# A change to a kernel

A Trainium2 kernel in raw Bass. Each change is traced through the code before it is run; then its result is given, and at the end why.

## The inputs

The reference program's inputs, by name, type and shape:

~~~text
x: float32 [8, 112, 256]
ctx_768: float32 [8, 375, 192]
g_xattn: float32 [1]
g_ffn: float32 [1]
L0_xattn_Wq: float32 [256, 256]
L0_xattn_bq: float32 [256]
L0_xattn_Wk: float32 [192, 256]
L0_xattn_bk: float32 [256]
L0_xattn_Wv: float32 [192, 256]
L0_xattn_bv: float32 [256]
L0_xattn_Wo: float32 [256, 256]
L0_xattn_bo: float32 [256]
L0_ffn_wg: float32 [256, 8]
L0_ffn_W: float32 [8, 256, 256]
L0_ffn_b: float32 [8, 256]
~~~

## The kernel

This version passes the check below. Parts that the changes do not touch are left out, as marked.

~~~python
from contextlib import ExitStack
import numpy as np
import concourse.bass as bass
from concourse import mybir
F32 = mybir.dt.float32
BF16 = mybir.dt.bfloat16
I32 = mybir.dt.int32
ALU = mybir.AluOpType
ACT = mybir.ActivationFunctionType
AX = mybir.AxisListType
B, NQ, D = 8, 112, 256
NK, DC = 375, 192
H, HD = 16, 16
E, CAP = 8, 112
SLOTS = E * CAP
EPS = 1e-5
SCALE = HD ** -0.5
KC = DC // 2
NCH = 3
CK = NK // NCH
G = H // 4
UNITS = G * NCH
HALF = UNITS // 2
KQ = NK + NQ
APART = 8
K_PART = (0, 0, 0, 1, 1, 2)
Q_PART = (0, 1, 2, 0, 1, 0)
NPROD = len(K_PART)
MAXROW = 128 - 2
LAID = 16 * 2 * NPROD
TWO_ONES = float(np.array([0x3F803F80], np.uint32).view(np.float32)[0])
FAR = 4096
RING = 3
ROW = 2 * D + 2
GATE, TOKEN, X1 = D, D + 1, D + 2
HEADS = ((0, 1), (2,), (3, 4), (5, 6), (7,), (8, 9), (10,), (11, 12), (13,), (14, 15), (), ())
LATE_HEADS = ((0, 1), (2, 3), (4, 5), (6, 7), (8, 9), (10,), (11, 12), (13,), (14, 15), (), (), ())
K_AT, Q_AT, V_AT = (0, 1), (2, 3), (7, 8, 9)
PV_AT, WO_AT, X2T_AT, LOGITS_AT, MAX_AT = (0, 6), 4, 0, 3, 11
HI_AT, MID_AT, VE_AT, X2E_AT = (4, 4), (6, 6), (9, 10), 1
LATE_PV_AT, LATE_TURN_AT, LATE_WO_AT, LATE_ADD_AT = (4, 7), (8, 9), 11, 11
LAST_SPLIT_AT, LAST_MAX_AT, LAST_X2T_AT, LAST_LOGITS_AT = (3, 8), (4, 9), 3, 4
TOP_AT, EXP_AT, PLACES_AT, GATES_AT = 3, 4, 5, 5
REST_AT, TURN_AT, SUMS_AT, SCALE_AT, BACK_AT, ADD_AT, STAT_AT, SPLIT_AT = (5, 5), 1, 2, 2, 3, 6, (7, 7), 9
UNIT = tuple((n,) for n in range(UNITS))
TWO_UNITS = tuple((2 * n, 2 * n + 1) if n < HALF else () for n in range(UNITS))
LAST = B - 1
FIRST_OF_LAST = ((), (), (), (), (), (), (), (0,), (1,), (2, 3), (4,), (5,))
ROUTED = ((0, 6), (6, 7), (7, 8))
SENT = B - 1
def heads_in(t, n):
    return (HEADS if t + 2 < B else LATE_HEADS)[n]
def units_in(t, n):
    return (UNIT if t + 2 < B else TWO_UNITS)[n]
def build(nc, x, ctxT, gx, gf, wq, bq, wk, wv, wo, bo, wg, wT, be, out):
    slots = nc.dram_tensor("slots", (SLOTS, ROW), F32).ap()
    out_rows = out.rearrange("b n d -> (b n) d")
    with ExitStack() as stack:
        def sb(name, shape, dt=F32):
            return stack.enter_context(nc.sbuf_tensor(name, shape, dt))
        def ps(name, shape):
            return stack.enter_context(nc.psum_tensor(name, shape, F32))
        def sem(name):
            return stack.enter_context(nc.semaphore(name))
        wq_sb = sb("wq_sb", [128, 2, D])
        bq_rows = sb("bq_rows", [128, D], BF16)
        ones_b = sb("ones_b", [128, NQ], BF16)
        wk_sb = sb("wk_sb", [128, 2, D])
        wv_sb = sb("wv_sb", [128, 2, D])
        wo_sb = sb("wo_sb", [128, 2, D])
        bo_sb = sb("bo_sb", [NQ, D])
        tbo = sb("tbo", [NQ, D])
        wg_sb = sb("wg_sb", [128, 2, E])
        wT_sb = sb("wT_sb", [128, E, 2, D])
        be_sb = sb("be_sb", [NQ, E, D])
        gate_sb = sb("gate_sb", [NQ, 2])
        tanh_sb = sb("tanh_sb", [NQ, 2])
        ident = sb("ident", [128, 128])
        ident_b = sb("ident_b", [NQ, NQ], BF16)
        half = sb("half", [NQ, B])
        before = sb("before", [NQ, NQ], BF16)
        every = sb("every", [NQ, NQ], BF16)
        expert_no = sb("expert_no", [NQ, B, E])
        x_sb = sb("x_sb", [NQ, B, D])
        rows = sb("rows", [NQ, B, ROW])
        ctx_sb = sb("ctx_sb", [128, RING, 2, NK])
        st1 = sb("st1", [NQ, B, 6])
        mv1 = sb("mv1", [NQ, B, 2])
        ve1 = sb("ve1", [NQ, B])
        rs1 = sb("rs1", [NQ, B])
        xn = sb("xn", [NQ, B, D])
        xnT = sb("xnT", [128, B + 1, 2, NQ])
        parts_k = sb("parts_k", [128, 2, 3, 2, NK], BF16)
        parts_q = sb("parts_q", [128, 2, 3, 2, NQ], BF16)
        rest_k = sb("rest_k", [128, 2, NK])
        rest_q = sb("rest_q", [128, 2, NQ])
        k6_flat = sb("k6", [128, RING, H * NK], BF16)
        k6 = k6_flat[:, :, :].rearrange("p r (h n) -> p r h n", n=NK)
        q6_flat = sb("q6", [128, RING, H * NQ], BF16)
        q6 = q6_flat[:, :, :].rearrange("p r (h n) -> p r h n", n=NQ)
        v_sb = sb("v_sb", [128, RING, NCH, H, 32])
        nmax = sb("nmax", [NQ, H])
        mparts = sb("mparts", [NQ, 2, H], BF16)
        mrows = sb("mrows", [2 * H, NQ], BF16)
        last_mrows = sb("last_mrows", [H, 2, NQ], BF16)
        prob = sb("prob", [128, UNITS, 4 * NQ])
# ... lines 107 to 138 left out
        s_x = sem("first_x_loaded")
        s_x12 = sem("x_1_2_loaded")
        s_xrest = sem("x_rest_loaded")
        s_gate = sem("gates_loaded")
        s_tanh = sem("tanh_ready")
        s_wk = sem("wk_loaded")
        s_wk2 = sem("wk_for_odd_heads_loaded")
# ... lines 146 to 161 left out
        s_xnT = sem("xnT_in_psum")
        s_xnTe = sem("xnT_ready")
        s_kq = sem("kq_in_psum")
        s_hi = sem("kq_hi_ready")
# ... lines 166 to 229 left out
        def keys_of(b):
            return 2 * b + 2
        def queries_of(b):
            return 2 * b + 3 if b else 2
        def order_of(b):
            return tuple(range(0, H, 2)) + tuple(range(1, H, 2)) if b == 0 else tuple(range(H))
        def k_psum(b):
            return pj[:, :, 0:NK]
        def q_psum(b):
            if b == 0:
                return st[1][:, 0:2 * NQ].rearrange("p (m n) -> p m n", m=2)
            return pj[:, :, NK:KQ]
        def v_psum01(b):
            return (sc[0][0:CK, :] if b == 0 else pj[0:CK, 0, :]).rearrange(
                "p (c h d) -> p c h d", c=2, h=H)
        def v_psum2(b):
            return (sc[1][0:CK, 0:D] if b == 0 else pj[0:CK, 1, 0:D]).rearrange("p (h d) -> p h d", h=H)
        XN_TURNS = (((0, 1), st[0]), ((1, 3), misc), ((3, 5), st[0]), ((5, 7), st[1]), ((7, 8), misc))
        def logits_at(lo, hi):
            return misc[0:NQ, 448 + lo * E:448 + hi * E]
        def places_at(lo, hi):
            return misc[0:NQ, 256:256 + (hi - lo) * E]
        turned_max = misc[0:2 * H, 256:256 + NQ]
        dense_banks = (st[0], st[1], pv, sc[0])
        block = stack.enter_context(nc.Block())
        @block.sync
        def _(sp):
            ctx_b = ctxT.rearrange("c p b n -> p b c n")
            def load_ctx(b):
                sp.dma_start(ctx_sb[0:KC, b % RING, :, :], ctx_b[:, b, :, :])\
                  .then_inc(s_ctx[b % RING], 16)
            def lay_keys(b, part):
                for j in range(NPROD):
                    if K_PART[j] == part:
                        sp.dma_start(k6[j:128:APART, b % RING, :, :], parts_k[:, b % 2, part, :, :])\
                          .then_inc(s_laid[b % RING], 16)
            def lay_queries(b, part):
                for j in range(NPROD):
                    if Q_PART[j] == part:
                        sp.dma_start(q6[j:128:APART, b % RING, :, :], parts_q[:, b % 2, part, :, :])\
                          .then_inc(s_laid[b % RING], 16)
            def lay(b):
                for part, ready in enumerate((s_hi, s_mid, s_lo)):
                    ahead = 3 if ready is s_lo else 0
                    sp.wait_ge(ready, keys_of(b) - ahead)
                    lay_keys(b, part)
                    sp.wait_ge(ready, queries_of(b) - ahead)
                    lay_queries(b, part)
            def load_expert(e):
                sp.dma_start(wT_sb[:, e, :, :], wT[e].rearrange("c p f -> p c f")).then_inc(s_wT, 16)
# ... lines 280 to 284 left out
            load_ctx(1)
            sp.dma_start(x_sb[:, 1:3, :], x.rearrange("b p d -> p b d")[:, 1:3, :]).then_inc(s_x12, 16)
            sp.dma_start(x_sb[:, 3:B, :], x.rearrange("b p d -> p b d")[:, 3:B, :]).then_inc(s_xrest, 16)
            sp.wait_ge(s_pad, 2)
            def lay_first_keys(m, laid):
                for part, ready in enumerate((s_hi, s_mid, s_lo0)):
                    sp.wait_ge(ready, 1 + 2 * m)
                    for j in range(NPROD):
                        if K_PART[j] == part:
                            sp.dma_start(k6[j:128:APART, 0, m:H:2, :], parts_k[:, 0, part, m, :])\
                              .then_inc(laid, 16)
# ... lines 296 to 302 left out
            for n, g in enumerate((gx, gf)):
                sp.dma_start(gate_sb[:, n:n + 1], g.partition_broadcast(NQ)).then_inc(s_gate, 16)
            sp.dma_start(bo_sb[:, :], bo.partition_broadcast(NQ)).then_inc(s_bo, 16)
            sp.wait_ge(s_pad, 4)
# ... lines 307 to 310 left out
            for t in range(B + 1):
# ... lines 312 to 317 left out
                if t < LAST:
                    sp.wait_ge(s_mrows, t + 1)
                    sp.dma_start(q6[MAXROW:128, t % RING, :, :], mrows[:, :]).then_inc(s_mrow, 16)
                if 1 <= t and t + 2 < B:
                    sp.wait_ge(s_st, UNITS * t)
                    lay(t + 2)
# ... lines 324 to 352 left out
        def _(pe):
            def turn_xn(n):
                (lo, hi), bank = XN_TURNS[n]
                pe.wait_ge(s_xn, hi)
                for b in range(lo, hi):
                    for c in range(2):
                        at = (2 * (b - lo) + c) * NQ
                        mm = pe.transpose(bank[:, at:at + NQ], xn[:, b, c * 128:(c + 1) * 128],
                                          ident[0:NQ, 0:NQ])
                mm.then_inc(s_xnT, 1)
            def project_k(b, m):
                if m == 0:
                    pe.wait_ge(s_ctx[b % RING], 16 * (b // RING + 1))
                    if b >= 1:
                        pe.wait_ge(s_rest, 2 * b + 1)
                        pe.wait_ge(s_ve, 2 * (b - 1))
                for c in range(2):
                    mm = pe.matmul(pj[:, m, 0:NK], wk_sb[:, c, m * 128:(m + 1) * 128],
                                   ctx_sb[:, b % RING, c, :], start=(c == 0), stop=(c == 1))
                if b == 0:
                    mm.then_inc(s_kq, 1)
            def project_q(b, m):
                cols = slice(m * 128, (m + 1) * 128)
                at = q_psum(b)[:, m, :]
                for c in range(2):
                    pe.matmul(at, wq_sb[:, c, cols], xnT[:, b, c, :], start=(c == 0), stop=False)
                if b < 2:
                    mm = pe.matmul(at, bq_sb[0:1, cols], ones_row, start=False, stop=True)
                else:
                    mm = pe.matmul(at, bq_rows[:, cols], ones_b[:, :], start=False, stop=True)
                if m == 1:
                    mm.then_inc(s_kq, 1)
            def project_v(b, n):
                at = v_psum01(b)[:, n, :, :] if n < 2 else v_psum2(b)
                for c in range(2):
                    mm = pe.matmul(at.rearrange("p h d -> p (h d)"),
                                   ctx_sb[:, b % RING, c, n * CK:(n + 1) * CK], wv_sb[:, c, :],
                                   start=(c == 0), stop=(c == 1))
                if n >= 1:
                    mm.then_inc(s_v, 1)
            def scores(b, i):
                h = order_of(b)[i]
                if i == 0:
                    pe.wait_ge(s_laid[b % RING], LAID * (b // RING + 1))
                if h == 1 and b == 0:
                    pe.wait_ge(s_odd, 16 * NPROD)
                if 16 * b + i >= 2:
                    pe.wait_ge(s_max, 16 * b + i - 1)
                pe.matmul(sc[i % 2][0:NQ, 0:NK], q6[0:MAXROW, b % RING, h, :], k6[0:MAXROW, b % RING, h, :],
                          start=True, stop=True).then_inc(s_sc, 1)
            def turn_max(b):
                pe.wait_ge(s_mp, b + 1)
                if b >= 2:
                    pe.wait_ge(s_x1, b - 1)
                pe.matmul(turned_max, mparts[:, :, :].rearrange("p j h -> p (j h)"),
                          ident_b[:, :], start=True, stop=True).then_inc(s_mT, 1)
            def turn_last_max(part):
                pe.wait_ge(s_mp, LAST + part + 1)
                if part == 0:
                    pe.wait_ge(s_ve, 2 * B)
                pe.matmul(pj[0:H, part, 0:NQ], last_parts[:, part, :, :].rearrange("p j h -> p (j h)"),
                          ident_b[:, :], start=True, stop=True).then_inc(s_mT, 1)
            def scores_T(b, n):
                g, c = divmod(n, NCH)
                if n == 0:
                    pe.wait_ge(s_mrow, 16 * (b + 1))
                if b == LAST and n == HALF:
                    pe.wait_ge(s_mrow, 16 * (b + 2))
                if UNITS * b + n >= 2:
# ... lines 422 to 428 left out
            def probs_v(b, n):
                g, c = divmod(n, NCH)
                pe.wait_ge(s_p, UNITS * b + n + 1)
                if n == 0:
                    pe.wait_ge(s_ve, 2 * b + 2)
                    if b == 0:
                        pe.wait_ge(s_vones, 1)
                    else:
                        pe.wait_ge(s_pvT, b)
                for j in range(4):
                    mm = pe.matmul(pv[32 * j:32 * j + 32, g * NQ:(g + 1) * NQ],
                                   v_sb[0:CK, b % RING, c, 4 * g + j, :],
                                   prob[0:CK, n, j * NQ:(j + 1) * NQ],
                                   start=(c == 0), stop=(c == NCH - 1), tile_position=(0, 32 * j))
                if n % HALF == HALF - 1:
                    mm.then_inc(s_pv, 1)
            def half_of_probs_v(b, part):
                for n in range(part * HALF, (part + 1) * HALF):
                    probs_v(b, n)
            def through_wo(b):
                pe.wait_ge(s_on, b + 1)
                for g in range(2):
                    mm = pe.matmul(misc[0:NQ, 0:D], onorm[:, g, :], wo_sb[:, g, :],
                                   start=(g == 0), stop=(g == 1))
                mm.then_inc(s_op, 1)
            def turn_xn2(b):
                pe.wait_ge(s_xn2, b + 1)
                for c in range(2):
                    mm = pe.transpose(misc[:, c * NQ:(c + 1) * NQ],
                                      rows[:, b, c * 128:(c + 1) * 128], ident[0:NQ, 0:NQ])
                mm.then_inc(s_x2T, 1)
            def logits(b):
                pe.wait_ge(s_x2Te, b + 1)
                for c in range(2):
                    mm = pe.matmul(logits_at(b, b + 1), x2T[:, b, c, :], wg_sb[:, c, :],
                                   start=(c == 0), stop=(c == 1))
                mm.then_inc(s_lg, 1)
            def places(n):
                lo, hi = ROUTED[n]
                pe.wait_ge(s_mask, n + 1)
                at = places_at(lo, hi)
                for b in range(hi - 1):
                    own_from = max(lo, b + 1)
                    pe.matmul(at[:, (own_from - lo) * E:], every[:, :],
                              maskb[:, b:b + 1, :].to_broadcast([NQ, hi - own_from, E]),
                              start=(b == 0), stop=False, skip_group_check=True)
                pe.matmul(at, before[:, :], maskb[:, lo:hi, :], start=False, stop=True,
                          skip_group_check=True).then_inc(s_place, 1)
            pe.wait_ge(s_wk, 16)
            pe.wait_ge(s_dconst, 1)
            project_k(0, 0)
            pe.wait_ge(s_ident, 1)
            turn_xn(0)
            pe.wait_ge(s_wq, 32)
            pe.wait_ge(s_xnTe, 1)
            project_q(0, 0)
            project_q(0, 1)
            pe.wait_ge(s_wk2, 16)
            project_k(0, 1)
            pe.wait_ge(s_wv, 16)
            for n in range(NCH):
                project_v(0, n)
            pe.wait_ge(s_cones, 2)
            project_k(1, 0)
            project_k(1, 1)
            turn_xn(1)
            pe.wait_ge(s_xnTe, 2)
            project_q(1, 0)
            project_q(1, 1)
            pe.wait_ge(s_ve, 2)
            for t in range(B):
                if t == 1:
                    pe.wait_ge(s_wo, 16)
                    pe.wait_ge(s_wg, 16)
                for n in range(UNITS):
                    heads = heads_in(t, n)
                    for h in heads[0:1]:
                        scores(t, h)
                    if t + 2 < B:
                        for m in range(2):
                            if n == K_AT[m]:
                                project_k(t + 2, m)
                        if n == Q_AT[0]:
                            if t == 0:
                                pe.wait_ge(s_bq, 1)
                                turn_xn(2)
                                turn_xn(3)
                            if t == 1:
                                turn_xn(4)
                                pe.wait_ge(s_xnTe, len(XN_TURNS) - 1)
                            if t == 5:
                                pe.wait_ge(s_xnTe, len(XN_TURNS))
                        for m in range(2):
                            if n == Q_AT[m]:
                                project_q(t + 2, m)
                    if 2 <= t < LAST and n == WO_AT:
                        through_wo(t - 2)
                    if t + 1 < B:
                        if n == V_AT[0]:
                            pe.wait_ge(s_rest, min(2 * t + 7, 2 * B + 1))
                            pe.wait_ge(s_ve, 2 * t + 2)
                        for c in range(NCH):
                            if n == V_AT[c]:
                                project_v(t + 1, c)
                    for h in heads[1:]:
                        scores(t, h)
                    if n == PV_AT[0] and 2 <= t < LAST:
                        half_of_probs_v(t - 2, 1)
                    if 1 <= t < 6 and n == PV_AT[1]:
                        half_of_probs_v(t - 1, 0)
                    if t >= 1:
                        for u in units_in(t, n):
                            scores_T(t - 1, u)
                    if t == LAST:
                        for u in FIRST_OF_LAST[n]:
                            scores_T(LAST, u)
                    if 3 <= t and n == X2T_AT:
                        pe.wait_ge(s_mrows, t)
                        if t == LAST:
                            pe.wait_ge(s_x1, LAST - 1)
                        turn_xn2(t - 3)
                    if 3 <= t and n == LOGITS_AT:
                        logits(t - 3)
                    if t < LAST and n == MAX_AT:
                        turn_max(t)
                    if t >= 6:
                        for part in range(2):
                            if n == LATE_PV_AT[part]:
                                half_of_probs_v(t - 1, part)
                        if n == LATE_WO_AT:
                            if t == LAST:
                                pe.wait_ge(s_slot, 1)
                            else:
                                pe.wait_ge(s_mrows, t + 1)
                            through_wo(t - 1)
                    if t == LAST:
                        if n == LAST_X2T_AT:
                            turn_xn2(LAST - 2)
                        if n == LAST_LOGITS_AT:
                            logits(LAST - 2)
                        if n == PLACES_AT:
                            pe.wait_ge(s_tri, 2)
                            places(0)
                        for part in range(2):
                            if n == LAST_MAX_AT[part]:
                                turn_last_max(part)
            turn_xn2(LAST - 1)
            for u in range(HALF, UNITS):
                scores_T(LAST, u)
                if u == HALF:
                    half_of_probs_v(LAST, 0)
                if u == HALF + 1:
                    logits(LAST - 1)
                if u == HALF + 4:
                    places(1)
            half_of_probs_v(LAST, 1)
            def turn_expert(e):
                pe.wait_ge(s_xin[e], 16)
                if e >= 2:
                    pe.wait_ge(s_xinTe, e - 1)
                for c in range(2):
                    mm = pe.transpose(sc[e % 2][:, c * CAP:(c + 1) * CAP],
                                      xin[:, e, c * 128:(c + 1) * 128], ident[0:CAP, 0:CAP])
                mm.then_inc(s_xinT, 1)
            def product(e):
                pe.wait_ge(s_xinTe, e + 1)
                if e >= 2:
                    pe.wait_ge(s_res, e - 1)
                for c in range(2):
                    mm = pe.matmul(pj[0:CAP, e % 2, 0:D], xinT[e][:, c, :], wT_sb[:, e, c, :],
                                   start=(c == 0), stop=(c == 1))
                mm.then_inc(s_y, 1)
            def dense(n):
                for c in range(2):
                    mm = pe.matmul(dense_banks[n][0:NQ, :], x2T[:, B - 1, c, :],
                                   wT_sb[:, 2 * n:2 * n + 2, c, :], start=(c == 0), stop=(c == 1))
                mm.then_inc(s_dense, 1)
# ... lines 606 to 636 left out
        def _(act):
            act.dma_start(x_sb[:, 0, :], x[0, :, :]).then_inc(s_x, 16)
            act.dma_start(wq_sb[:, :, :], wq.rearrange("c p n -> p c n")).then_inc(s_wq, 16)
            act.dma_start(bq_sb, bq[0, :].partition_broadcast(3)).then_inc(s_wq, 16)
            def leave(dst, src, signal):
                nc.scalar.activation(dst, src, ACT.Copy).then_inc(signal, 1)
            def leave_xnT(n):
                (lo, hi), bank = XN_TURNS[n]
                act.wait_ge(s_xnT, n + 1)
                leave(xnT[:, lo:hi, :, :].rearrange("p b c n -> p (b c n)"),
                      bank[:, 0:2 * (hi - lo) * NQ], s_xnTe)
            def leave_hi_k(b):
                act.wait_ge(s_kq, 3 + b)
                if b >= 2:
                    act.wait_ge(s_laid[(b - 2) % RING], LAID * ((b - 2) // RING + 1))
                leave(parts_k[:, b % 2, 0, :, :], k_psum(b), s_hi)
            def leave_hi_q(b):
                act.wait_ge(s_kq, 3 + b if b else 2)
                leave(parts_q[:, b % 2, 0, :, :], q_psum(b), s_hi)
            def leave_mid_k(b):
                act.wait_ge(s_rest, keys_of(b))
                leave(parts_k[:, b % 2, 1, :, :], rest_k[:, :, :], s_mid)
            def leave_mid_q(b):
                act.wait_ge(s_rest, queries_of(b))
                leave(parts_q[:, b % 2, 1, :, :], rest_q[:, :, :], s_mid)
            def leave_v01(b):
                act.wait_ge(s_v, 2 * b + 1)
                if b >= RING:
                    act.wait_ge(s_pv, 2 * (b - RING) + 2)
                leave(v_sb[0:CK, b % RING, 0:2, :, 0:HD], v_psum01(b), s_ve)
            def leave_v2(b):
                act.wait_ge(s_v, 2 * b + 2)
                leave(v_sb[0:CK, b % RING, 2, :, 0:HD], v_psum2(b), s_ve)
            def probs(b, n):
                act.wait_ge(s_st, UNITS * b + n + 1)
                if b >= 1:
                    act.wait_ge(s_pv, 2 * (b - 1) + n // HALF + 1)
                nc.scalar.activation(prob[0:CK, n, :], st[n % 2][0:CK, 0:4 * NQ], ACT.Exp,
                                     scale=SCALE).then_inc(s_p, 1)
            def leave_last_max(part):
                act.wait_ge(s_mT, LAST + part + 1)
                leave(last_mrows[:, part, :], pj[0:H, part, 0:NQ], s_mrows)
            def leave_hi_of_first(m):
                act.wait_ge(s_kq, 1 + 2 * m)
                leave(parts_k[:, 0, 0, m, :], pj[:, m, 0:NK], s_hi)
            def leave_mid_of_first(m):
                act.wait_ge(s_rest, 1 + 2 * m)
                leave(parts_k[:, 0, 1, m, :], rest_k[:, m, :], s_mid)
            def lay_first_queries():
                act.wait_ge(s_hi, 2)
                for j in range(NPROD):
                    if Q_PART[j] == 0:
                        act.dma_start(q6[j:128:APART, 0, :, :], parts_q[:, 0, 0, :, :])\
                          .then_inc(s_laid[0], 16)
            def leave_x2T(b):
                act.wait_ge(s_x2T, b + 1)
                leave(x2T[:, b, :, :].rearrange("p c n -> p (c n)"), misc[:, 0:2 * NQ], s_x2Te)
            def router_exp(n):
                lo, hi = ROUTED[n]
                act.wait_ge(s_shift, n + 1)
                nc.scalar.activation(expd[:, lo:hi, :], shifted[:, lo:hi, :], ACT.Exp).then_inc(s_exp, 1)
            leave_xnT(0)
            leave_hi_of_first(0)
            leave_mid_of_first(0)
            leave_hi_q(0)
            leave_mid_q(0)
            leave_hi_of_first(1)
            act.wait_ge(s_pad, 2)
            lay_first_queries()
            leave_mid_of_first(1)
            leave_v01(0)
            leave_v2(0)
            leave_xnT(1)
            leave_hi_k(1)
            leave_hi_q(1)
            leave_mid_k(1)
            leave_mid_q(1)
            act.wait_ge(s_gate, 32)
            nc.scalar.activation(tanh_sb[:, :], gate_sb[:, :], ACT.Tanh).then_inc(s_tanh, 1)
            for t in range(B):
                for n in range(UNITS):
                    if t == 0 and n == Q_AT[0]:
                        leave_xnT(2)
                        leave_xnT(3)
                    if t == 1 and n == Q_AT[0]:
                        leave_xnT(4)
                    if t >= 1:
                        for u in units_in(t, n):
                            probs(t - 1, u)
                    if t == LAST:
                        for u in FIRST_OF_LAST[n]:
                            probs(LAST, u)
                    if t + 2 < B:
                        if n == HI_AT[0]:
                            leave_hi_k(t + 2)
                        if n == HI_AT[1]:
                            leave_hi_q(t + 2)
                        if n == MID_AT[0]:
                            leave_mid_k(t + 2)
                        if n == MID_AT[1]:
                            leave_mid_q(t + 2)
                    if 3 <= t and n == X2E_AT:
                        leave_x2T(t - 3)
                    if t == LAST:
                        if n == LAST_X2T_AT:
                            leave_x2T(LAST - 2)
                        for part in range(2):
                            if n == LAST_MAX_AT[part]:
                                leave_last_max(part)
                        if n == EXP_AT:
                            router_exp(0)
                    if t + 1 < B:
                        if n == VE_AT[0]:
                            leave_v01(t + 1)
                        if n == VE_AT[1]:
                            leave_v2(t + 1)
            for u in range(HALF, UNITS):
                probs(LAST, u)
                if u == HALF:
                    leave_x2T(LAST - 1)
                if u == HALF + 3:
                    router_exp(1)
            def leave_expert(e):
                act.wait_ge(s_xinT, e + 1)
                leave(xinT[e].rearrange("p c n -> p (c n)"), sc[e % 2][:, 0:2 * CAP], s_xinTe)
            for e in range(4):
                leave_expert(e)
            leave_expert(4)
            leave_x2T(LAST)
            leave_expert(5)
            leave_expert(6)
            router_exp(2)
            leave_expert(7)
            act.wait_ge(s_mixT, 1)
            leave(mixT[:, :], misc[0:E, 0:NQ], s_mixTe)
        @block.vector
        def _(dve):
            chained = [0]
            def link(ins):
                chained[0] += 1
                ins.then_inc(s_chain, 1)
                dve.wait_ge(s_chain, chained[0])
            def statistics(lo, hi):
                for b in range(lo, hi):
                    ins = nc.vector.bn_stats(st1[:, b, :], x_sb[:, b, :])
                link(ins)
                for b in range(lo, hi):
                    ins = nc.vector.bn_aggr(mv1[:, b, :], st1[:, b, :])
                ins.then_inc(s_stat, 1)
            def normalise(n, lo, hi):
                dve.wait_ge(s_rstd, n + 1)
                for b in range(lo, hi):
                    nc.vector.scalar_tensor_tensor(xn[:, b, :], x_sb[:, b, :], mv1[:, b, 0:1],
                                                   rs1[:, b:b + 1].to_broadcast([NQ, D]),
                                                   ALU.subtract, ALU.mult).then_inc(s_xn, 1)
            def rest_of_k(b):
                dve.wait_ge(s_hi, queries_of(b))
                if b == 1:
                    dve.wait_ge(s_lo0, 3)
                else:
                    dve.wait_ge(s_lo, 2 * (b - 1))
                nc.vector.tensor_tensor(rest_k[:, :, :], k_psum(b), parts_k[:, b % 2, 0, :, :],
                                        ALU.subtract).then_inc(s_rest, 1)
            def rest_of_q(b):
                dve.wait_ge(s_hi, queries_of(b))
                nc.vector.tensor_tensor(rest_q[:, :, :], q_psum(b), parts_q[:, b % 2, 0, :, :],
                                        ALU.subtract).then_inc(s_rest, 1)
            def rest_of_first(m):
                dve.wait_ge(s_hi, 1 + 2 * m)
                nc.vector.tensor_tensor(rest_k[:, m, :], pj[:, m, 0:NK], parts_k[:, 0, 0, m, :],
                                        ALU.subtract).then_inc(s_rest, 1)
            def lo_of_first(m):
                dve.wait_ge(s_mid, 1 + 2 * m)
                nc.vector.tensor_tensor(parts_k[:, 0, 2, m, :], rest_k[:, m, :], parts_k[:, 0, 1, m, :],
                                        ALU.subtract).then_inc(s_lo0, 1)
            def lo_of_first_q():
                dve.wait_ge(s_mid, 2)
                nc.vector.tensor_tensor(parts_q[:, 0, 2, :, :], rest_q[:, :, :], parts_q[:, 0, 1, :, :],
                                        ALU.subtract).then_inc(s_lo0, 1)
            def take_max(b, i):
                h = order_of(b)[i]
                dve.wait_ge(s_sc, 16 * b + i + 1)
                nc.vector.tensor_reduce(nmax[:, h:h + 1], sc[i % 2][0:NQ, 0:NK], axis=AX.X, op=ALU.max,
                                        negate=True).then_inc(s_max, 1)
            def split_max(b):
                dve.wait_ge(s_max, 16 * (b + 1))
                if b >= 1:
                    dve.wait_ge(s_mT, b)
                nc.vector.tensor_copy(mparts[:, 0, :], nmax[:, :]).then_inc(s_mhi, 1)
                dve.wait_ge(s_mhi, b + 1)
                nc.vector.tensor_tensor(mparts[:, 1, :], nmax[:, :], mparts[:, 0, :], ALU.subtract)\
                    .then_inc(s_mp, 1)
            def leave_max_rows(b):
                dve.wait_ge(s_mT, b + 1)
                if b >= 1:
                    dve.wait_ge(s_mrow, 16 * b)
                nc.vector.tensor_copy(mrows[:, :], turned_max).then_inc(s_mrows, 1)
            def split_last_max(part):
                these = slice(part * 8, part * 8 + 8)
                dve.wait_ge(s_max, 16 * LAST + 8 * (part + 1))
                if part == 0:
                    dve.wait_ge(s_mT, LAST)
                nc.vector.tensor_copy(last_parts[:, part, 0, :], nmax[:, these]).then_inc(s_mhi, 1)
                dve.wait_ge(s_mhi, LAST + part + 1)
                nc.vector.tensor_tensor(last_parts[:, part, 1, :], nmax[:, these], last_parts[:, part, 0, :],
                                        ALU.subtract).then_inc(s_mp, 1)
            turned = pvT[:, :].rearrange("p (k i) -> p k i", i=32)
            blocks = NQ * G // 32
            def turn_heads(b):
                dve.wait_ge(s_pv, 2 * b + 2)
                nc.vector.transpose(pvT[:, :], pv[:, 0:G * NQ]).then_inc(s_pvT, 1)
            def invert_sums(b):
                dve.wait_ge(s_pvT, b + 1)
                nc.vector.reciprocal(rden[:, :], turned[:, :, HD]).then_inc(s_rden, 1)
            def scale_heads(b):
                dve.wait_ge(s_rden, b + 1)
                nc.vector.tensor_tensor(
                    onT[:, :].rearrange("p (k s d) -> p s k d", s=2, d=HD),
                    pvT[:, :].rearrange("p (s k i) -> p s k i", s=2, i=32)[:, :, :, 0:HD],
                    rden[:, :].rearrange("p (s k) -> p s k", s=2).unsqueeze(3)
                              .to_broadcast([128, 2, blocks // 2, HD]), ALU.mult).then_inc(s_onT, 1)
            def turn_back(b):
                dve.wait_ge(s_onT, b + 1)
                nc.vector.transpose(onorm[:, :, :].rearrange("p g n -> p (g n)"), onT[:, :])\
                    .then_inc(s_on, 1)
            def normalise_heads(b):
                turn_heads(b)
                invert_sums(b)
                scale_heads(b)
                turn_back(b)
            def add_x(b):
                dve.wait_ge(s_op, b + 1)
                nc.vector.scalar_tensor_tensor(rows[:, b, X1:X1 + D], misc[0:NQ, 0:D], tanh_sb[:, 0:1],
                                               x_sb[:, b, :], ALU.mult, ALU.add).then_inc(s_x1, 1)
            def sums_2(b):
                dve.wait_ge(s_x1, b + 1)
                nc.vector.bn_stats(st2[:, b, :], rows[:, b, X1:X1 + D]).then_inc(s_bn2, 1)
            def variance_2(b):
                dve.wait_ge(s_bn2, b + 1)
                nc.vector.bn_aggr(mv2[:, b, :], st2[:, b, :]).then_inc(s_stat2, 1)
            def normalise_2(b):
                dve.wait_ge(s_rstd2, b - 5)
                nc.vector.tensor_scalar(rows[:, b, 0:D], rows[:, b, X1:X1 + D], mv2[:, b, 0:1],
                                        rs2[:, b:b + 1], ALU.subtract, ALU.mult).then_inc(s_xn2, 1)
            def top_expert(n):
                lo, hi = ROUTED[n]
                lg = logits_at(lo, hi).rearrange("p (b e) -> p b e", e=E)
                each = [NQ, hi - lo, E]
                dve.wait_ge(s_lg, hi)
                link(nc.vector.tensor_reduce(lmax[:, lo:hi], lg, axis=AX.X, op=ALU.max))
                top = lmax[:, lo:hi].unsqueeze(2).to_broadcast(each)
                nc.vector.tensor_tensor(shifted[:, lo:hi, :], lg, top, ALU.subtract).then_inc(s_shift, 1)
                link(nc.vector.tensor_tensor(hit[:, lo:hi, :], lg, top, ALU.is_equal))
                link(nc.vector.scalar_tensor_tensor(cand[:, lo:hi, :], hit[:, lo:hi, :], -float(E),
                                                    expert_no[:, lo:hi, :], ALU.mult, ALU.add))
                link(nc.vector.tensor_reduce(idx[:, lo:hi], cand[:, lo:hi, :], axis=AX.X, op=ALU.min))
                nc.vector.tensor_tensor(maskb[:, lo:hi, :], cand[:, lo:hi, :],
                                        idx[:, lo:hi].unsqueeze(2).to_broadcast(each), ALU.is_equal)\
                    .then_inc(s_mask, 1)
            def gates(n):
                lo, hi = ROUTED[n]
                dve.wait_ge(s_exp, n + 1)
                link(nc.vector.tensor_reduce(esum[:, lo:hi], expd[:, lo:hi, :], axis=AX.X, op=ALU.add))
                link(nc.vector.reciprocal(esum[:, lo:hi], esum[:, lo:hi]))
                link(nc.vector.tensor_scalar(rows[:, lo:hi, GATE], esum[:, lo:hi], tanh_sb[:, 1:2], None,
                                             ALU.mult))
            def find_places(n):
                lo, hi = ROUTED[n]
                dve.wait_ge(s_place, n + 1)
                before_me = places_at(lo, hi).rearrange("p (b e) -> p b e", e=E)
                link(nc.vector.tensor_tensor(own[:, lo:hi, :], before_me, maskb[:, lo:hi, :], ALU.mult))
                link(nc.vector.tensor_reduce(place[:, lo:hi], own[:, lo:hi, :], axis=AX.X, op=ALU.add))
            def assign(n):
                lo, hi = ROUTED[n]
                nc.vector.tensor_scalar(first[:, lo:hi], idx[:, lo:hi], float(E), float(CAP),
                                        ALU.add, ALU.mult)
                find_places(n)
                nc.vector.tensor_scalar(lost[:, lo:hi], place[:, lo:hi], float(CAP), float(FAR),
                                        ALU.is_ge, ALU.mult)
                link(nc.vector.tensor_tensor(slotf[:, lo:hi], first[:, lo:hi], place[:, lo:hi], ALU.add))
                nc.vector.tensor_tensor(slot[:, lo:hi], slotf[:, lo:hi], lost[:, lo:hi], ALU.add)\
                    .then_inc(s_slot, 1)
            def weigh_last():
                b = B - 1
                find_places(2)
                link(nc.vector.scalar_tensor_tensor(kept[:, :], place[:, b:b + 1], float(CAP),
                                                    rows[:, b, GATE:GATE + 1], ALU.is_lt, ALU.mult))
                nc.vector.tensor_scalar(mix[:, :], maskb[:, b, :], kept[:, :], None, ALU.mult)\
                    .then_inc(s_mix, 1)
            nc.vector.memset(ctx_sb[96:128, 0, :, :], 1.0)
            nc.vector.memset(ones_row, 1.0).then_inc(s_dconst, 1)
            nc.vector.memset(q6_flat[:, 0, :].bitcast(F32), 0.0).then_inc(s_pad, 1)
            dve.wait_ge(s_ident, 1)
            nc.vector.tensor_copy(ident_b[:, :], ident[0:NQ, 0:NQ]).then_inc(s_dconst, 1)
            dve.wait_ge(s_x, 16)
            statistics(0, 1)
            normalise(0, 0, 1)
            rest_of_first(0)
            dve.wait_ge(s_x12, 16)
            statistics(1, 3)
            rest_of_q(0)
            lo_of_first(0)
            lo_of_first_q()
            rest_of_first(1)
            normalise(1, 1, 3)
            lo_of_first(1)
            dve.wait_ge(s_xrest, 16)
            statistics(3, B)
            rest_of_k(1)
            rest_of_q(1)
            for t in range(B):
                for n in range(UNITS):
                    heads = heads_in(t, n)
                    for h in heads[0:1]:
                        take_max(t, h)
                    if t == 0 and n == 0:
                        normalise(2, 3, B)
                    if 2 <= t < LAST:
                        if n == TURN_AT:
                            turn_heads(t - 2)
                        if n == SUMS_AT:
                            invert_sums(t - 2)
                        if n == BACK_AT:
                            turn_back(t - 2)
                        if n == ADD_AT:
                            if t == 2:
                                dve.wait_ge(s_xbo, 1)
                            add_x(t - 2)
                        if n == STAT_AT[0]:
                            sums_2(t - 2)
                    if t + 2 < B and n == REST_AT[0]:
                        rest_of_k(t + 2)
                    for h in heads[1:]:
                        take_max(t, h)
                    if 2 <= t < LAST:
                        if n == SCALE_AT:
                            scale_heads(t - 2)
                        if n == STAT_AT[1]:
                            variance_2(t - 2)
                    if t + 2 < B and n == REST_AT[1]:
                        rest_of_q(t + 2)
                    if t == 0 and n == 7:
                        dve.wait_ge(s_tanh, 1)
                        dve.wait_ge(s_bo, 16)
                        nc.vector.tensor_scalar(tbo[:, :], bo_sb[:, :], tanh_sb[:, 0:1], None, ALU.mult)\
                            .then_inc(s_tbo, 1)
                    if t >= 6:
                        if n == LATE_TURN_AT[0]:
                            turn_heads(t - 1)
                            invert_sums(t - 1)
                        if n == LATE_TURN_AT[1]:
                            scale_heads(t - 1)
                            turn_back(t - 1)
                    if t == LAST:
                        for part in range(2):
                            if n == LAST_SPLIT_AT[part]:
                                split_last_max(part)
                        if n == TOP_AT:
                            dve.wait_ge(s_eno, 1)
                            dve.wait_ge(s_token, 1)
                            top_expert(0)
                        if n == GATES_AT:
                            gates(0)
                            assign(0)
                    elif n == SPLIT_AT:
                        split_max(t)
                    if n == MAX_AT and t < LAST:
                        leave_max_rows(t)
                    if t >= 6 and n == LATE_ADD_AT:
                        add_x(t - 1)
                        sums_2(t - 1)
                        variance_2(t - 1)
            normalise_2(LAST - 1)
            top_expert(1)
            gates(1)
            assign(1)
            dve.wait_ge(s_be, 16)
            def add_bias(e):
                dve.wait_ge(s_xin[e], 16)
                dve.wait_ge(s_xinx[e], 16)
                nc.vector.scalar_tensor_tensor(yb[:, e, :], be_sb[:, e, :], xin[:, e, GATE:GATE + 1],
                                               xin[:, e, X1:X1 + D], ALU.mult, ALU.add).then_inc(s_yb, 1)
            def result(e):
                dve.wait_ge(s_yb, e + 1)
                dve.wait_ge(s_y, e + 1)
                nc.vector.scalar_tensor_tensor(res[:, e, :], pj[0:CAP, e % 2, 0:D],
                                               xin[:, e, GATE:GATE + 1], yb[:, e, :],
                                               ALU.mult, ALU.add).then_inc(s_res, 1)
            normalise_heads(LAST)
            add_bias(0)
            add_bias(1)
            add_x(LAST)
            sums_2(LAST)
# ... lines 1030 to 1056 left out
        def _(pool):
            chained = [0]
            def link(ins):
                chained[0] += 1
                ins.then_inc(s_pchain, 1)
                pool.wait_ge(s_pchain, chained[0])
            def rstd(ve, mv, rs, lo, hi):
                link(nc.gpsimd.tensor_scalar(ve[:, lo:hi], mv[:, lo:hi, 1], EPS, None, ALU.add))
                return nc.gpsimd.tensor_tensor(rs[:, lo:hi], ve[:, lo:hi], half[:, lo:hi], ALU.pow)
            def first_rstd(n, lo, hi):
                pool.wait_ge(s_stat, n + 1)
                rstd(ve1, mv1, rs1, lo, hi).then_inc(s_rstd, 1)
            def lo_k(b):
                pool.wait_ge(s_mid, keys_of(b))
                nc.gpsimd.tensor_tensor(parts_k[:, b % 2, 2, :, :], rest_k[:, :, :],
                                        parts_k[:, b % 2, 1, :, :], ALU.subtract).then_inc(s_lo, 1)
            def lo_q(b):
                pool.wait_ge(s_mid, queries_of(b))
                nc.gpsimd.tensor_tensor(parts_q[:, b % 2, 2, :, :], rest_q[:, :, :],
                                        parts_q[:, b % 2, 1, :, :], ALU.subtract).then_inc(s_lo, 1)
            def normalise_2(b):
                pool.wait_ge(s_stat2, b + 1)
                link(rstd(ve2, mv2, rs2, b, b + 1))
                nc.gpsimd.tensor_scalar(rows[:, b, 0:D], rows[:, b, X1:X1 + D], mv2[:, b, 0:1],
                                        rs2[:, b:b + 1], ALU.subtract, ALU.mult).then_inc(s_xn2, 1)
            def split_query_bias():
                pool.wait_ge(s_wq, 32)
                link(nc.gpsimd.tensor_copy(bq_part[:, 0, :], bq_sb))
                link(nc.gpsimd.tensor_tensor(bq_rest, bq_sb, bq_part[:, 0, :], ALU.subtract))
                link(nc.gpsimd.tensor_copy(bq_part[:, 1, :], bq_rest))
                link(nc.gpsimd.tensor_tensor(bq_rows[0:3, :], bq_rest, bq_part[:, 1, :], ALU.subtract))
                link(nc.gpsimd.tensor_copy(bq_rows[0:2, :], bq_part[0:2, 1, :]))
                nc.gpsimd.tensor_copy(bq_rows[0:1, :], bq_part[0:1, 0, :]).then_inc(s_bq, 1)
            def scatter(lo, hi):
                for b in range(lo, hi):
                    nc.gpsimd.indirect_dma_start(
                        slots, bass.IndirectOffsetOnAxis(ap=slot[:, b:b + 1], axis=0), rows[:, b, :],
                        None, bounds_check=SLOTS - 1, oob_is_err=False).then_inc(s_scat, 16)
# ... lines 1095 to 1162 left out
def kernel(x, ctx_768, g_xattn, g_ffn, L0_xattn_Wq, L0_xattn_bq, L0_xattn_Wk, L0_xattn_bk,
# ... lines 1164 to 1167 left out
    def by_dim(w):
        w = np.asarray(w)
        lead = w.shape[:-1]
        return w.reshape(*lead, H // 2, 2, HD).transpose(*range(len(lead)), -2, -1, -3).reshape(*lead, D)
    def with_bias(w, b):
        laid = np.zeros((2, 128, D), w.dtype)
        laid[:, 0:KC, :] = w.reshape(2, KC, D)
        laid[1, KC, :] = b
        return laid
    arrays = {
        "x": np.asarray(x),
# ... lines 1179 to 1192 left out
    args = [nc.dram_tensor(n, a.shape, mybir.dt.from_np(a.dtype), kind="ExternalInput").ap()
            for n, a in arrays.items()]
    args.append(nc.dram_tensor("out", (B, NQ, D), F32, kind="ExternalOutput").ap())
    build(nc, *args)
    return run_bass_kernel_spmd(nc, [arrays], core_ids=[0]).results[0]["out"]
~~~

## The check

Each version is built for the chip and then run in the instruction-level simulator with its race detector on. The run must end, and the outputs must be finite and agree with the reference within bounds. A version can fail by a data race, a semaphore race, a deadlock, NaN or inf, wrong values, a read of memory that it has not written, or a refusal by the build. The simulator fills memory that was never written with NaN and refuses most reads of bytes that still belong to an earlier tile.

## Change 1, to the kernel above

~~~diff
--- before.py
+++ after.py
@@ -35,13 +35,13 @@
 GATE, TOKEN, X1 = D, D + 1, D + 2
 HEADS = ((0, 1), (2,), (3, 4), (5, 6), (7,), (8, 9), (10,), (11, 12), (13,), (14, 15), (), ())
 LATE_HEADS = ((0, 1), (2, 3), (4, 5), (6, 7), (8, 9), (10,), (11, 12), (13,), (14, 15), (), (), ())
-K_AT, Q_AT, V_AT = (0, 1), (2, 3), (7, 8, 9)
+K_AT, Q_AT, V_AT = ((4, 5), (0, 1)), ((6, 7), (2, 3)), ((9, 10, 11), (7, 8, 9))
 PV_AT, WO_AT, X2T_AT, LOGITS_AT, MAX_AT = (0, 6), 4, 0, 3, 11
-HI_AT, MID_AT, VE_AT, X2E_AT = (4, 4), (6, 6), (9, 10), 1
+HI_AT, MID_AT, VE_AT, X2E_AT = ((7, 8), (4, 4)), ((9, 9), (6, 6)), ((11, 11), (9, 10)), 1
 LATE_PV_AT, LATE_TURN_AT, LATE_WO_AT, LATE_ADD_AT = (4, 7), (8, 9), 11, 11
 LAST_SPLIT_AT, LAST_MAX_AT, LAST_X2T_AT, LAST_LOGITS_AT = (3, 8), (4, 9), 3, 4
 TOP_AT, EXP_AT, PLACES_AT, GATES_AT = 3, 4, 5, 5
-REST_AT, TURN_AT, SUMS_AT, SCALE_AT, BACK_AT, ADD_AT, STAT_AT, SPLIT_AT = (5, 5), 1, 2, 2, 3, 6, (7, 7), 9
+REST_AT, TURN_AT, SUMS_AT, SCALE_AT, BACK_AT, ADD_AT, STAT_AT, SPLIT_AT = ((8, 8), (5, 5)), 1, 2, 2, 3, 6, (7, 7), 9
 UNIT = tuple((n,) for n in range(UNITS))
 TWO_UNITS = tuple((2 * n, 2 * n + 1) if n < HALF else () for n in range(UNITS))
 LAST = B - 1
@@ -50,6 +50,8 @@
 SENT = B - 1
 def heads_in(t, n):
     return (HEADS if t + 2 < B else LATE_HEADS)[n]
+def at(table, t):
+    return table[1 if t else 0]
 def units_in(t, n):
     return (UNIT if t + 2 < B else TWO_UNITS)[n]
 def build(nc, x, ctxT, gx, gf, wq, bq, wk, wv, wo, bo, wg, wT, be, out):
@@ -491,10 +493,6 @@
             pe.wait_ge(s_cones, 2)
             project_k(1, 0)
             project_k(1, 1)
-            turn_xn(1)
-            pe.wait_ge(s_xnTe, 2)
-            project_q(1, 0)
-            project_q(1, 1)
             pe.wait_ge(s_ve, 2)
             for t in range(B):
                 if t == 1:
@@ -504,11 +502,17 @@
                     heads = heads_in(t, n)
                     for h in heads[0:1]:
                         scores(t, h)
+                    if t == 0 and n == 0:
+                        turn_xn(1)
+                    if t == 0 and n == 1:
+                        pe.wait_ge(s_xnTe, 2)
+                        project_q(1, 0)
+                        project_q(1, 1)
                     if t + 2 < B:
                         for m in range(2):
-                            if n == K_AT[m]:
+                            if n == at(K_AT, t)[m]:
                                 project_k(t + 2, m)
-                        if n == Q_AT[0]:
+                        if n == at(Q_AT, t)[0]:
                             if t == 0:
                                 pe.wait_ge(s_bq, 1)
                                 turn_xn(2)
@@ -519,16 +523,16 @@
                             if t == 5:
                                 pe.wait_ge(s_xnTe, len(XN_TURNS))
                         for m in range(2):
-                            if n == Q_AT[m]:
+                            if n == at(Q_AT, t)[m]:
                                 project_q(t + 2, m)
                     if 2 <= t < LAST and n == WO_AT:
                         through_wo(t - 2)
                     if t + 1 < B:
-                        if n == V_AT[0]:
+                        if n == at(V_AT, t)[0]:
                             pe.wait_ge(s_rest, min(2 * t + 7, 2 * B + 1))
                             pe.wait_ge(s_ve, 2 * t + 2)
                         for c in range(NCH):
-                            if n == V_AT[c]:
+                            if n == at(V_AT, t)[c]:
                                 project_v(t + 1, c)
                     for h in heads[1:]:
                         scores(t, h)
@@ -709,16 +713,16 @@
             leave_xnT(1)
             leave_hi_k(1)
             leave_hi_q(1)
+            act.wait_ge(s_gate, 32)
+            nc.scalar.activation(tanh_sb[:, :], gate_sb[:, :], ACT.Tanh).then_inc(s_tanh, 1)
             leave_mid_k(1)
             leave_mid_q(1)
-            act.wait_ge(s_gate, 32)
-            nc.scalar.activation(tanh_sb[:, :], gate_sb[:, :], ACT.Tanh).then_inc(s_tanh, 1)
             for t in range(B):
                 for n in range(UNITS):
-                    if t == 0 and n == Q_AT[0]:
+                    if t == 0 and n == at(Q_AT, t)[0]:
                         leave_xnT(2)
                         leave_xnT(3)
-                    if t == 1 and n == Q_AT[0]:
+                    if t == 1 and n == at(Q_AT, t)[0]:
                         leave_xnT(4)
                     if t >= 1:
                         for u in units_in(t, n):
@@ -727,13 +731,13 @@
                         for u in FIRST_OF_LAST[n]:
                             probs(LAST, u)
                     if t + 2 < B:
-                        if n == HI_AT[0]:
+                        if n == at(HI_AT, t)[0]:
                             leave_hi_k(t + 2)
-                        if n == HI_AT[1]:
+                        if n == at(HI_AT, t)[1]:
                             leave_hi_q(t + 2)
-                        if n == MID_AT[0]:
+                        if n == at(MID_AT, t)[0]:
                             leave_mid_k(t + 2)
-                        if n == MID_AT[1]:
+                        if n == at(MID_AT, t)[1]:
                             leave_mid_q(t + 2)
                     if 3 <= t and n == X2E_AT:
                         leave_x2T(t - 3)
@@ -746,9 +750,9 @@
                         if n == EXP_AT:
                             router_exp(0)
                     if t + 1 < B:
-                        if n == VE_AT[0]:
+                        if n == at(VE_AT, t)[0]:
                             leave_v01(t + 1)
-                        if n == VE_AT[1]:
+                        if n == at(VE_AT, t)[1]:
                             leave_v2(t + 1)
             for u in range(HALF, UNITS):
                 probs(LAST, u)
@@ -932,24 +936,25 @@
             statistics(0, 1)
             normalise(0, 0, 1)
             rest_of_first(0)
-            dve.wait_ge(s_x12, 16)
-            statistics(1, 3)
             rest_of_q(0)
             lo_of_first(0)
             lo_of_first_q()
             rest_of_first(1)
+            lo_of_first(1)
+            dve.wait_ge(s_x12, 16)
+            statistics(1, 3)
             normalise(1, 1, 3)
-            lo_of_first(1)
             dve.wait_ge(s_xrest, 16)
             statistics(3, B)
-            rest_of_k(1)
-            rest_of_q(1)
             for t in range(B):
                 for n in range(UNITS):
                     heads = heads_in(t, n)
                     for h in heads[0:1]:
                         take_max(t, h)
-                    if t == 0 and n == 0:
+                    if t == 0 and n == 2:
+                        rest_of_k(1)
+                        rest_of_q(1)
+                    if t == 0 and n == 3:
                         normalise(2, 3, B)
                     if 2 <= t < LAST:
                         if n == TURN_AT:
@@ -964,7 +969,7 @@
                             add_x(t - 2)
                         if n == STAT_AT[0]:
                             sums_2(t - 2)
-                    if t + 2 < B and n == REST_AT[0]:
+                    if t + 2 < B and n == at(REST_AT, t)[0]:
                         rest_of_k(t + 2)
                     for h in heads[1:]:
                         take_max(t, h)
@@ -973,7 +978,7 @@
                             scale_heads(t - 2)
                         if n == STAT_AT[1]:
                             variance_2(t - 2)
-                    if t + 2 < B and n == REST_AT[1]:
+                    if t + 2 < B and n == at(REST_AT, t)[1]:
                         rest_of_q(t + 2)
                     if t == 0 and n == 7:
                         dve.wait_ge(s_tanh, 1)
~~~

### Trace

1. Hunks in order.
   - Tables: `K_AT, Q_AT, V_AT`, `HI_AT, MID_AT, VE_AT` and `REST_AT` become pairs, a row for t=0 and a row for later t. The later row holds the old numbers.
   - A helper `at(table, t)` is added.
   - PE prologue: `turn_xn(1)`, the wait `s_xnTe >= 2` and `project_q(1, 0..1)` leave. They return at t=0, n=0 and n=1 (banks misc and pj; `s_xnT`, `s_xnTe`, `s_kq`).
   - PE loop: `project_k`, `project_q` and `project_v` are placed through `at(...)`.
   - ACT prologue: Tanh with its `s_gate` wait moves ahead of `leave_mid_k(1)` and `leave_mid_q(1)`.
   - ACT loop: `leave_xnT`, hi, mid and v leaves are placed through `at`.
   - DVE prologue: `statistics(1,3)` moves after `lo_of_first(1)`. `rest_of_k(1)` and `rest_of_q(1)` move to t=0 n=2, and `normalise(2,3,B)` to n=3.
   - DVE loop: `REST_AT` goes through `at`.

2. Does the name `at` clash? `at = q_psum(b)[...]`, `at = v_psum01(b)...`, `at = places_at(lo, hi)` and `at = (2 * (b - lo) + c) * NQ` all sit inside nested helpers, which do not call the new function. They are local there, so the loop body sees the module function. No printed body of an engine function assigns `at`.

3. Semaphore numbering.
   - `s_kq`: k(0,0)=1, q(0)=2, k(0,1)=3, q(1)=4, q(2)=5. `leave_hi_k(1)` waits 4 and `leave_hi_k(2)` waits 5.
   - `s_rest`: first(0)=1, q(0)=2, first(1)=3, k(1)=4, q(1)=5, k(2)=6, q(2)=7.
   - `s_lo0`: 1, 2, 3 in the same order as before.
   - `s_hi`: 1, 2, 3, then 4 and 5 for b=1, and 6 and 7 for b=2.
   - `s_stat` still counts groups 0, 1, 2.
   
   Every numbered wait keeps its meaning.

4. DVE prologue: can it stall? `lo_of_first(1)` waits `s_mid >= 3`, from ACT `leave_mid_of_first(1)`. That comes after `act.wait_ge(s_pad, 2)` and `s_rest >= 3`. `rest_of_first(1)` precedes it on DVE and needs `s_hi` 3, from ACT `leave_hi_of_first(1)`, which waits for a PE projection in the prologue. `statistics(1,3)` now follows, so Pool's `first_rstd(1)` starts later. A cycle would need Pool to give its share of `s_pad` 2 only after `first_rstd(1)`. The lines with that order are left out (partly left out: kernel), so this stays a small residue.

5. PE at t=0.
   - n=0: `scores(0,0)` waits `s_laid[0] >= 192`. Its last inputs are `lo_of_first(0)` and `lo_of_first_q()`, both in the DVE prologue. `turn_xn(1)` waits `s_xn >= 3`, given by `normalise(1,1,3)`, also in the prologue. Then `scores(0,1)`.
   - n=1: `scores(0,2)` waits `s_max >= 1`, from `take_max(0,0)`. The wait `s_xnTe >= 2` is met by ACT `leave_xnT(1)`, which follows `leave_v2(0)` and needs only `s_xnT` 2. `project_q(1,1)` brings `s_kq` to 4.
   - n=2: `scores(0,3)` waits `s_max` 2.
   
   No step here needs a DVE item behind it.

6. DVE at t=0 n=2: `take_max(0,3)` needs `s_sc` 4, given by PE n=2, which lies after `project_q(1)`. `rest_of_k(1)` then waits `s_hi >= 5`. ACT reaches it through `leave_hi_q(1)` on `s_kq` 4, with no wait on gates before it. `s_lo0 >= 3` was met in the prologue. The circle feared here is open.

7. Tanh before the mid leaves: could `s_gate` depend on the mid of batch 1? The SP gate loads come after `lay_first_keys`, whose deepest wait is `s_lo0 >= 3`, already signalled in the DVE prologue. The printed loads precede `sp.wait_ge(s_pad, 4)`. Then `leave_mid_k(1)` waits `s_rest` 4 and `leave_mid_q(1)` waits 5, both met by DVE n=2. `s_tanh` for `tbo` at n=7 arrives earlier than before.

8. Pool: `lo_k(1)` and `lo_q(1)` wait `s_mid` 4 and 5, now supplied after DVE n=2. If Pool issues these ahead of `first_rstd(2)`, DVE first needs that at n=3, after the rest work it depends on. If `split_query_bias` follows them, PE asks for `s_bq` at n=6. Either order can proceed.

9. PSUM pj.
   - `project_k(1,0)` waits `s_rest >= 3`, so the reads of batch 0 have ended.
   - `project_q(1)` writes columns NK:KQ of the banks that hold finished k. The Trainium skill's page on PSUM says that a starting matmul clears status bits and not data, so k stays. Readers of either bank wait for `s_kq` 4, so no bank collision occurs.
   - At n=4 `project_k(2,0)` waits `s_rest >= 5`, which follows both ACT copies through `s_hi` 5 and both DVE subtractions.
   - Between n=2 and n=3 PE touches only `sc`.

10. Misc and st banks.
    - `turn_xn(1)` fills misc columns 0:448, read by `leave_xnT(1)`. `turn_max(0)` at n=11 writes misc after PE has itself waited on `s_xnTe` 2.
    - `turn_xn(2)` and `turn_xn(3)` write st[0] and st[1] at n=6. `s_xn` 5 and 7 come from `normalise(2,3,B)` at DVE n=3. The old contents of st[1], `q_psum(0)`, were read before `s_rest` 3.
    - Is `scores_T(0,0)` at t=1 n=0 ordered after `leave_xnT(2)`? Part of `scores_T` is left out. In the same trip `project_k(3,0)` waits `s_ve >= 4`, signalled by ACT n=11, behind the n=6 leaves in ACT's strict FIFO. PE also waited `s_rest` 7 at n=9, which rests on `s_hi` 7 from later ACT work. Ordered.

11. Batch 2 chain.
    - PE n=4 and n=5 do k, n=6 and n=7 do q, giving `s_kq` 5. `xnT[:, 2]` came from `turn_xn(1)`, and `bq_rows` is covered by `s_bq` at n=6.
    - ACT n=7 and n=8 give `s_hi` 6 and 7. `leave_hi_k(2)` waits `s_laid[0] >= 192`.
    - DVE n=8, after `take_max(0,13)`, waits `s_hi` 7 and `s_lo` 2, then gives `s_rest` 6 and 7.
    - ACT n=9 does mid.
    - PE n=9 waits `s_rest >= min(7, 17)=7` and `s_ve >= 2`, then runs `project_v(1,0)`. DVE n=8 needs nothing from PE beyond `scores` 13, issued at PE n=8. No cycle.

12. Overwrite of `parts_k[:, 0]` by `leave_hi_k(2)` while odd-head key DMAs may still read it: `s_laid[0]` 192 may not count those. PE's `scores(0,8)` at n=5 waits `s_odd >= 96`, and `s_kq` 5 now comes from PE n=7, behind it. The new placement puts the overwrite after the odd loads.

13. v of batch 1: `project_v(1,0..2)` run at n=9, 10, 11. `s_v` becomes 3 at n=10 and 4 at n=11, and ACT n=11 waits 3 then 4. It reads bank 0 while PE writes bank 1, which are different banks. At t=1 n=0 `project_k(3,0)` needs `s_rest` 7 and `s_ve` 4, and both are supplied. ACT's next item, `probs(0,0)`, lies behind the leaves, so it cannot hold them up.

14. End of t=0: `split_max(0)` at DVE n=9 needs `s_max` 16. PE issues scores 14 and 15 at n=9. `turn_max(0)` at n=11 gets `s_mp` 1, and `leave_max_rows(0)` gets `s_mT` 1. SP's `s_mrows` wait follows. Any `lay(2)` ahead of it waits on work from DVE n=8 and ACT n=9. `scores(1,0)` needs `s_laid[1]`, whose last input is Pool's `lo` of batch 1, available since n=2.

15. Buffers rest_k and rest_q: `rest_of_k(1)` overwrites after `s_lo0` 3, hence after ACT's mid read (`s_mid` 3) and the DVE lo read. `rest_of_k(2)` waits `s_lo` 2, after both Pool reads of batch 1. Trips t=1, t=3 and t=7 use the old rows unchanged. t=7 has no `t + 2 < B` work.

16. Weighing: no fault is found. The riskiest new access is `project_k(2,0)` overwriting pj after the delayed `rest_of_k(1)`, and `pe.wait_ge(s_rest, 2 * b + 1)` closes it. The residue is the unseen order of Pool and SP around `s_pad`. The forecast is a pass.

Verdict before the run: it passes the check (chance of passing: 86 in 100).

### Result

The version passed the check.

## Why change 1 passed

A near version deadlocked:

~~~text
DeadlockException: Deadlock detected!
simulate(): machine quiescent with 27 timeline(s) still parked — deadlock:
  core 0 I-121: parked on SemWait { wait: SyncWait { sync_type: semaphore, id: 130, ant_name: Some("kq_mid_ready"), wait_mode: sem_ge_imm, wait_value: Some(7), wait_reg: None }, receive_overhead_ns: 0 }
  core 0 I-1991: parked on SemWait { wait: SyncWait { sync_type: semaphore, id: 129, ant_name: Some("kq_rest_ready"), wait_mode: sem_ge_imm, wait_value: Some(7), wait_reg: None }, receive_overhead_ns: 8 }
[cut]
~~~

From that version to this one:

~~~diff
--- before.py
+++ after.py
@@ -42,5 +42,5 @@
 LAST_SPLIT_AT, LAST_MAX_AT, LAST_X2T_AT, LAST_LOGITS_AT = (3, 8), (4, 9), 3, 4
 TOP_AT, EXP_AT, PLACES_AT, GATES_AT = 3, 4, 5, 5
-REST_AT, TURN_AT, SUMS_AT, SCALE_AT, BACK_AT, ADD_AT, STAT_AT, SPLIT_AT = ((8, 9), (5, 5)), 1, 2, 2, 3, 6, (7, 7), 9
+REST_AT, TURN_AT, SUMS_AT, SCALE_AT, BACK_AT, ADD_AT, STAT_AT, SPLIT_AT = ((8, 8), (5, 5)), 1, 2, 2, 3, 6, (7, 7), 9
 UNIT = tuple((n,) for n in range(UNITS))
 TWO_UNITS = tuple((2 * n, 2 * n + 1) if n < HALF else () for n in range(UNITS))
~~~

The tightest place is trip t=0, n=9. PE issues `scores(0,14)`, then meets `pe.wait_ge(s_rest, min(2 * t + 7, 2 * B + 1))`, value 7, and issues `scores(0,15)` only behind it. Increment 7 is `rest_of_q(2)`. With `REST_AT` row `(8, 8)` DVE issues it at n=8, after `take_max(0,13)`, whose score PE issued at n=8. ACT's `s_hi` 7 comes from n=7 and n=8, and `s_lo` 2 from Pool's batch 1. Nothing on that path needs score 15.

The near row `(8, 9)` puts `rest_of_q(2)` after both calls at n=9. DVE then waits in `take_max(0,15)` for `s_sc` 16, PE waits for `s_rest` 7, and `rest_of_q(2)` stands behind DVE's wait. The message fits: one instruction is parked on `kq_rest_ready` at 7, likely PE's wait or ACT's `leave_mid_q(2)`, and one on `kq_mid_ready` at 7, likely SP's `lay(2)` or Pool's `lo_q(2)`. The DVE wait is not in the uncut part. The deciding rule is in-order issue on each engine, read from the code's order of calls and waits. The later row `(5, 5)` clears the V wait at n=7 by two slots of n.

The trace in hindsight. The forecast was right. Step 11 decided it: it set PE's wait for 7 at n=9 against DVE n=8, which "needs nothing from PE beyond `scores` 13". It did not note that with `rest_of_q(2)` one slot of n later `take_max(0,15)` would close a cycle, and step 16 named the pj overwrite as riskiest, while the near run shows how narrow the n=9 margin is. Steps 4, 7, 8, 10 and 14 rest partly on left-out lines of Pool, SP or `scores_T`. The pass settles the doubt about `s_pad` and the order of Pool and SP for the simulated run; behaviour on a chip was not run.

To carry over. When a producer is moved between numbered slots of an unrolled schedule, compare its place with the consumer's wait inside the same slot, including calls such as `heads[1:]` that stand behind that wait on one engine and before the producer on the other.
